# A change to a kernel

A Trainium2 kernel in raw Bass. Each change is traced through the code before it is run; then its result is given, and at the end why.

## The inputs

From the reference program:

~~~python
kernel_name = 'mk_adaln_attn_ffn_d1_seqx_r8_685fd6'
~~~

The reference program's inputs, by name, type and shape:

~~~text
x: float32 [128, 32, 256]
cond_2048: float32 [128, 256]
L0_cond_W_ih: float32 [256, 768]
L0_cond_W_hh: float32 [256, 768]
L0_cond_b_ih: float32 [768]
L0_cond_b_hh: float32 [768]
L0_attn_Wq: float32 [256, 256]
L0_attn_bq: float32 [256]
L0_attn_Wk: float32 [256, 256]
L0_attn_bk: float32 [256]
L0_attn_Wv: float32 [256, 256]
L0_attn_bv: float32 [256]
L0_attn_Wo: float32 [256, 256]
L0_attn_bo: float32 [256]
L0_cond2_coupling: float32 [256, 256]
L0_cond2_bias: float32 [256]
L0_ffn_w_gate: float32 [832, 256]
L0_ffn_w_up: float32 [832, 256]
L0_ffn_w_down: float32 [256, 832]
~~~

## The kernel

This version passes the check below. Parts that the changes do not touch are left out, as marked.

~~~python
from contextlib import ExitStack
import concourse.bass as bass
from concourse import mybir
F32 = mybir.dt.float32
BF16 = mybir.dt.bfloat16
ALU = mybir.AluOpType
ACT = mybir.ActivationFunctionType
X = mybir.AxisListType.X
T = 32
B = 128
NI = 832
NK = 7
DT = 0.01
EPSILON = 0.08
ALPHA = 0.7
BETA = 0.8
CLAMP = 20.0
MAGIC = 12582912.0
TINY = 1e-5
class Engine:
    def __init__(self, name, sem):
        self.name, self.sem, self.count, self.todo, self.seen = name, sem, 0, [], {}
    def __call__(self, make, *waits, inc=True):
        need = []
        for w in waits:
            if w is not None and self.seen.get(id(w[0]), 0) < w[1]:
                self.seen[id(w[0])] = w[1]
# ... lines 28 to 32 left out
    def run(self, eng):
        for make, need, inc in self.todo:
            for sem, value in need:
                eng.wait_ge(sem, value)
            ins = make(eng)
            if inc:
                ins.then_inc(self.sem, 1)
def build(nc, xT, condT, wih, whh, bih, bhh, wq, wk, wv, wo, bqkvo, coupT, cbias, wgT, wuT, wdT, out):
# ... lines 41 to 43 left out
    A = K1 * BETA
    SH = ALPHA / BETA
    with ExitStack() as ctx:
        def sb(name, shape, dt=F32):
            return ctx.enter_context(nc.sbuf_tensor(name, shape, dt))
        def sem(name):
            return ctx.enter_context(nc.semaphore(name))
        PS = ctx.enter_context(nc.psum_tensor("PS", [128, 8, 512], F32))
        x_s = sb("x_s", [128, 2, T * B])
        h_s = sb("h_s", [128, 2, T * B])
        q_s = sb("q_s", [128, 2, T * B])
        k_s = sb("k_s", [128, 2, T * B])
        x1n = k_s[:, :, :].rearrange("p c n -> p (c n)").rearrange("p (t d) -> p t d", d=256)
        cond = sb("cond", [128, 2, B])
        wrk = sb("wrk", [128, 4864])
        coup = sb("coup", [128, 2, 256])
        wo_s = sb("wo_s", [128, 2, 256])
        wqkv = sb("wqkv", [128, 3, 2, 256])
        bi = sb("bi", [128, 6])
        bh = sb("bh", [128, 6])
        bg = sb("bg", [128, 6])
        ba = sb("ba", [128, 4, 2])
        cb = sb("cb", [128, 2])
        ident = sb("ident", [128, 128])
        identb = sb("identb", [128, 128], BF16)
        ones = sb("ones", [128, 128])
        wg_q = sb("wg_q", [128, 2, NI], BF16)
        wu_q = sb("wu_q", [128, 2, NI], BF16)
        wd_q = sb("wd_q", [128, NK, 256], BF16)
        wsum = sb("wsum", [128, 4])
        wmean = sb("wmean", [128, 4])
        wscale = sb("wscale", [128, 4])
        big = sb("big", [128, 9216])
        s_pe, s_act, s_dve, s_pool = sem("s_pe"), sem("s_act"), sem("s_dve"), sem("s_pool")
        PE, AC, DV, PO = (Engine("tensor", s_pe), Engine("scalar", s_act),
                          Engine("vector", s_dve), Engine("gpsimd", s_pool))
        SP = Engine("sync", None)
        dma_sems = []
        def load(dst, src, *waits):
            s = sem(f"ld{len(dma_sems)}")
            dma_sems.append(s)
            SP(lambda e: e.dma_start(dst, src).then_inc(s, 16), *waits, inc=False)
            return (s, 16)
        kp = lambda d: d.rearrange("(k p) n -> p k n", p=128)
        xv = xT.rearrange("(k p) t b -> p k t b", p=128)
        whh_s = wrk[:, 0:1536].rearrange("p (k n) -> p k n", k=2)
        wih_s = wrk[:, 1536:3072].rearrange("p (k n) -> p k n", k=2)
        l_wih = load(wih_s, kp(wih))
        l_x = []
        def load_x(n):
            dst = x_s[:, :, n * 512:(n + 1) * 512].rearrange("p k (t b) -> p k t b", b=B)
            l_x.append([load(dst[:, k], xv[:, k, 4 * n:4 * n + 4, :]) for k in range(2)])
        load_x(0)
        l_bi, l_bh = load(bi[:, :], bih), load(bh[:, :], bhh)
        l_whh = load(whh_s, kp(whh))
        l_cond = load(cond[:, :, :], kp(condT))
        l_ba = load(ba[:, :, :], bqkvo)
        l_wqkv = [load(wqkv[:, i], kp(w)) for i, w in enumerate((wq, wk, wv))]
        load_x(1)
        wstage = wrk[:, 3072:3072 + 2 * NI]
        l_wg = load(wstage.rearrange("p (k n) -> p k n", k=2), kp(wgT))
        for n in range(2, 8):
            load_x(n)
        l_wo = load(wo_s[:, :, :], kp(wo))
        l_coup = load(coup[:, :, :], kp(coupT))
        l_cb = load(cb[:, :], cbias)
        t_o = PO(lambda e: e.memset(ones[:, :], 1.0))
        t_i = PO(lambda e: e.memset(ident[:, :], 0.0))
        t_id = PO(lambda e: e.affine_select(out=ident[:, :], in_=ident[:, :], compare_op=ALU.not_equal, fill=1.0,
                                            base=0, pattern=[[-1, 128]], channel_multiplier=1), t_i)
        t_idb = PO(lambda e: e.tensor_copy(identb[:, :], ident[:, :]), t_id)
        t_bg = DV(lambda e: e.tensor_tensor(bg[:, 0:4], bi[:, 0:4], bh[:, 0:4], ALU.add), l_bi, l_bh)
        t_bg = DV(lambda e: e.tensor_copy(bg[:, 4:6], bi[:, 4:6]), l_bi)
        def quantise(i, src, dst, loaded, size):
            t = DV(lambda e: e.tensor_reduce(wsum[:, i:i + 1], src, X, ALU.add, apply_absolute_value=True), loaded)
            t = PE(lambda e: e.matmul(PS[:, 7, i:i + 1], ones[:, :], wsum[:, i:i + 1], start=True, stop=True), t, t_o)
            t = DV(lambda e: e.tensor_scalar(wmean[:, i:i + 1], PS[:, 7, i:i + 1], 1.0 / size, TINY,
                                             ALU.mult, ALU.max), t)
            t = DV(lambda e: e.reciprocal(wscale[:, i:i + 1], wmean[:, i:i + 1]), t)
            t2 = DV(lambda e: e.tensor_scalar(dst, src, wscale[:, i:i + 1], 0.5, ALU.mult, ALU.is_gt), t)
            t1 = DV(lambda e: e.tensor_scalar(src, src, wscale[:, i:i + 1], -0.5, ALU.mult, ALU.is_lt), t2)
            return DV(lambda e: e.tensor_tensor(dst, dst, src, ALU.subtract), t1)
        gi = big[:, 0:6144].rearrange("p (r m n) -> p r m n", r=2, m=6)
        g_ar, g_r, g_u, g_v, g_n, g_az, g_z, g_o, g_zh, g_a, g_h0, g_h1 = (
            big[:, 6144 + 256 * i:6144 + 256 * (i + 1)] for i in range(12))
        bulk_free = [None] * 4
        bulk_n = [0]
        def bulk(weight, moving, evacuate, *waits):
            slot = bulk_n[0] % 4
            bulk_n[0] += 1
            bank = 3 + slot
            for k in range(2):
                t = PE(lambda e, k=k: e.matmul(PS[:, bank, :], weight(k), moving(k), start=k == 0, stop=k == 1),
                       bulk_free[slot], *waits, inc=k == 1)
            def later():
                bulk_free[slot] = evacuate(PS[:, bank, :], t)
                return bulk_free[slot]
            return later
        t_gi = {}
        gi_read = [None, None]
        def gi_unit(n, m):
            later = bulk(lambda k: wih_s[:, k, m * 128:(m + 1) * 128], lambda k: x_s[:, k, n * 512:(n + 1) * 512],
                           lambda p, t: AC(lambda e: e.activation(gi[:, n % 2, m, :], p, ACT.Identity,
                                                                  bias=bg[:, m:m + 1]), t, t_bg, gi_read[n % 2]),
                           l_wih, *l_x[n])
            def evac():
                t_gi[n] = later()
            return evac
        t_h = {}
        def qk_unit(n, i):
            w, m = divmod(i, 2)
            dst = (q_s, k_s)[w][:, m, :].rearrange("p (b t) -> p b t", t=T)[:, :, 4 * n:4 * n + 4]
            return bulk(lambda k: wqkv[:, w, k, m * 128:(m + 1) * 128], lambda k: hb[:, k, :, 4 * n:4 * n + 4],
                        lambda p, t: AC(lambda e: e.activation(dst, p.rearrange("p (b t) -> p b t", t=4),
                                                               ACT.Identity, bias=ba[:, w, m:m + 1]), t, l_ba),
                        l_wqkv[w], t_h[4 * n + 3])
        for m in range(6):
            gi_unit(0, m)()
        hprev = lambda k: cond[:, k, :]
        hfull = cond[:, :, :]
        tk_prev = t_wz = None
        hb = h_s[:, :, :].rearrange("p k (b t) -> p k b t", t=T)
        t_hp = l_cond
        t_ar = t_az = t_u = None
        PR, PN, PZ = PS[:, 0, 0:256], PS[:, 1, 0:256], PS[:, 2, 0:256]
        two = lambda a: a.rearrange("p (m n) -> p m n", m=2)
        t_oz = None
        fill = []
        t_qk = None
        for t in range(T):
            n, col = t // 4, (t % 4) * B
            gis = gi[:, n % 2, :, col:col + B]
            tk = {}
            for name, bank, m0, free in (("r", 0, 0, t_ar), ("n", 1, 4, t_u), ("z", 2, 2, t_az)):
                for m in range(2):
                    for k in range(2):
                        tk[name] = PE(lambda e, bank=bank, m=m, m0=m0, k=k, hp=hprev: e.matmul(
                            PS[:, bank, m * 128:(m + 1) * 128], whh_s[:, k, (m0 + m) * 128:(m0 + m + 1) * 128],
                            hp(k), start=k == 0, stop=k == 1), free, t_hp, l_whh, inc=(m, k) == (1, 1))
            if t % 4 == 0:
                fill = [(gi_unit, n + 1, m) for m in range(6)] if n < 7 else []
                if n > 0:
                    fill = [f for i in range(4) for f in fill[i * 3 // 2:(i + 1) * 3 // 2] + [(qk_unit, n - 1, i)]]
            share = -(-len(fill) // (4 - t % 4))
            evacs = [f(*a) for f, *a in fill[:share]]
            fill = fill[share:]
            t_ar = DV(lambda e, g=gis: e.tensor_tensor(two(g_ar), two(PR), g[:, 0:2], ALU.add), tk["r"], t_gi[n])
            t_r = AC(lambda e: e.activation(g_r, g_ar, ACT.Sigmoid), t_ar)
# ... lines 192 to 195 left out
            t_v = DV(lambda e, g=gis: e.tensor_tensor(two(g_v), two(g_u), g[:, 4:6], ALU.add), t_u)
            t_n = AC(lambda e: e.activation(g_n, g_v, ACT.Tanh), t_v)
# ... lines 198 to 202 left out
            t_a = DV(lambda e: e.tensor_tensor(g_a, g_n, g_o, ALU.mult), t_n, t_oz)
            hnew = two((g_h0, g_h1)[t % 2])
            t_hp = DV(lambda e, hn=hnew: e.tensor_tensor(hn, two(g_a), two(g_zh), ALU.add), t_a, t_zh,
# ... lines 206 to 208 left out
            hprev = lambda k, hn=hnew: hn[:, k]
# ... lines 210 to 212 left out
            if t == 4:
                t_wg = quantise(0, wstage, wg_q[:, :, :].rearrange("p k n -> p (k n)"),
                                l_wg, NI * 256)
                l_wu = load(wstage.rearrange("p (k n) -> p k n", k=2), kp(wuT), t_wg)
            if t == 8:
                t_wu = quantise(1, wstage, wu_q[:, :, :].rearrange("p k n -> p (k n)"),
                                l_wu, NI * 256)
            if t == 8:
                wdst = wrk[:, 3072:3072 + 1792]
                t_wz = DV(lambda e: e.memset(wrk[64:128, 3072 + 1536:3072 + 1792], 0.0), t_wu)
                wdv = wdst.rearrange("p (k n) -> p k n", k=NK)
                l_wd = [load(wdv[:, 0:6], wdT[0:768, :].rearrange("(k p) n -> p k n", p=128), t_wu),
                        load(wdv[0:64, 6], wdT[768:832, :], t_wu)]
            if t == 13:
                DV(lambda e: e.tensor_scalar(wsum[:, 3:4], wsum[:, 0:1], 1.0, None, ALU.mult), t_wz, l_wd[0], l_wd[1])
                t_wd = quantise(2, wdst, wd_q[:, :, :].rearrange("p k n -> p (k n)"), l_wd[0], NI * 256)
        for i in range(4):
            t_qk = qk_unit(7, i)()
        Vs = [big[:, 1024 * r:1024 * (r + 1)].rearrange("p (g n) -> p g n", g=4) for r in range(2)]
        PT = [big[:, 2048 + 2048 * r:4096 + 2048 * r].rearrange("p (u n) -> p u n", u=16) for r in range(2)]
# ... lines 233 to 235 left out
        t_old = [t_hp, gi_read[0], gi_read[1], t_oz, t_h[T - 1]]
# ... lines 237 to 241 left out
        a_S, a_V, a_Vp, a_sc, a_sm, a_e, a_p, a_PT, a_pv, a_F, a_o = ({} for _ in range(11))
        def unit(g, hd):
            return (hd % 2) * 8 + g * 2 + hd // 2
        def a_scores(i):
            for g in range(4):
                for hd in range(4):
                    a, kk, cc, u = 64 * (hd % 2), hd // 2, (4 * i + g) * 128, unit(g, hd)
                    a_S[i] = PE(lambda e, a=a, kk=kk, cc=cc, u=u: e.matmul(
                        PS[:, u // 4, u % 4 * 128:(u % 4 + 1) * 128], q_s[a:a + 64, kk, cc:cc + 128],
                        k_s[a:a + 64, kk, cc:cc + 128], start=True, stop=True),
                        t_qk, t_az, bulk_free[0], a_sc.get(i - 1), inc=hd == 3 and g == 3)
        def a_values(i, hf):
            for g in (2 * hf, 2 * hf + 1):
                for k in range(2):
                    r = PE(lambda e, k=k, g=g: e.matmul(
                        PS[:, 4, (g % 2) * 256:(g % 2) * 256 + 256], h_s[:, k, (4 * i + g) * 128:(4 * i + g + 1) * 128],
                        wqkv[:, 2, k, :], start=k == 0, stop=k == 1), a_V.get("free"), t_h[T - 1], bulk_free[1],
                        l_wqkv[2], inc=k == 1)
            a_Vp[i, hf] = r
        def a_keep_values(i, hf):
            a_V["free"] = a_V[i] = AC(lambda e: e.activation(
                Vs[i % 2][:, 2 * hf:2 * hf + 2, :].rearrange("p g n -> p (g n)"), PS[:, 4, :], ACT.Copy),
                a_Vp[i, hf], a_pv.get(i - 2), *t_old)
        def a_keep_scores(i):
            for r in quads:
                a_sc[i] = AC(lambda e, r=r: e.activation(Sc[r], banks[r, :, r], ACT.Copy, scale=0.5),
                             a_S[i], a_sm.get(i - 1), *t_old)
        def a_maximum(i):
            r = DV(lambda e: e.tensor_reduce(mx, Sc, X, ALU.max), a_sc[i], *t_old)
            a_sm[i] = DV(lambda e: e.tensor_tensor(Sm, Sc, bc(mx), ALU.subtract), r, a_e.get(i - 1))
        def a_exp(i):
            a_e[i] = AC(lambda e: e.activation(Ee, Sm, ACT.Exp), a_sm[i], a_p.get(i - 1))
        def a_normal(i):
            r = DV(lambda e: e.tensor_reduce(sm, Ee, X, ALU.add), a_e[i])
            r = DV(lambda e: e.reciprocal(ri, sm), r)
            a_p[i] = DV(lambda e: e.tensor_tensor(Pn, Ee, bc(ri), ALU.mult), r)
        def a_turn(i):
            for r in quads:
                a_PT[i] = DV(lambda e, r=r: e.transpose(PT[i % 2][r, :, r], Pn[r, :, :]), a_p[i], t_zero[i % 2],
                             a_pv.get(i - 2))
        def a_feats(i):
            for g in range(4):
                for hd in range(4):
                    a, off = 64 * (hd % 2), ((g % 2) * 2 + hd // 2) * 128
                    a_pv[i] = PE(lambda e, a=a, g=g, hd=hd, off=off: e.matmul(
                        PS[a:a + 64, 5 + g // 2, off:off + 128], Vs[i % 2][:, g, hd * 64:(hd + 1) * 64],
                        PT[i % 2][:, unit(g, hd), :], start=True, stop=True),
                        a_PT[i], a_V[i], a_F.get(i - 1), bulk_free[2], bulk_free[3], inc=hd == 3 and g == 3)
        def a_keep_feats(i):
            for kk in range(2):
                a_F[i] = AC(lambda e, kk=kk: e.activation(
                    q_s[:, kk, i * 512:(i + 1) * 512].rearrange("p (g n) -> p g n", g=4), feats[:, :, kk, :],
                    ACT.Identity, bias=ba[:, 2, kk:kk + 1]), a_pv[i], a_S[i])
        def a_project(i, m):
            for k in range(2):
                r = PE(lambda e, k=k: e.matmul(
                    PS[:, 7, :], wo_s[:, k, m * 128:(m + 1) * 128], q_s[:, k, i * 512:(i + 1) * 512],
                    start=k == 0, stop=k == 1), a_F[i], a_o.get("free"), l_wo, t_wd, inc=k == 1)
            a_o[i, m] = r
        def a_add(i, m):
            xd = x_s[:, m, :].rearrange("p (t b) -> p t b", b=B)[:, :, 16 * i:16 * i + 16]
            a_o["free"] = DV(lambda e: e.scalar_tensor_tensor(
                xd, PS[:, 7, :].rearrange("p (b t) -> p t b", t=T), ba[:, 3, m:m + 1], xd,
                ALU.add, ALU.add), a_o[i, m])
        for i in range(10):
# ... lines 307 to 312 left out
            if now:
# ... lines 314 to 318 left out
                a_keep_values(i, 1)
# ... lines 320 to 331 left out
        t_x1 = a_o["free"]
        t_cb = DV(lambda e: e.tensor_scalar(cb[:, :], cb[:, :], SH, None, ALU.subtract), l_cb)
        x1_bank, x1_done, t_dd = {}, {}, {}
        def x1_turn(n):
            bank = 2 + n % 4
            for j in range(4):
                r = PE(lambda e, j=j: e.transpose(
                    PS[:, bank, j * 128:(j + 1) * 128], x_s[:, j % 2, (2 * n + j // 2) * B:(2 * n + j // 2 + 1) * B],
                    ident[:, :]), t_x1, x1_bank.get(n % 4), t_id, a_sc[7], a_V[7], a_F[7], inc=j == 3)
            x1_done[n] = r
        def x1_keep(n):
            bank = 2 + n % 4
            dst = x1n[:, 2 * n:2 * n + 2, :].rearrange("p t d -> p (t d)")
            x1_bank[n % 4] = AC(lambda e: e.activation(dst, PS[:, bank, :], ACT.Copy), x1_done[n], a_S[7])
        def drive(n):
            for k in range(2):
                t_dd[n] = AC(lambda e, k=k: e.activation(
                    x_s[:, k, n * 512:(n + 1) * 512], x_s[:, k, n * 512:(n + 1) * 512], ACT.Identity,
                    bias=cb[:, k:k + 1]), t_cb, x1_done[2 * n + 1])
# ... lines 351 to 353 left out
        for n in (0, 1):
            x1_keep(n)
        def PQ(make, *waits):
            return PO(make, *waits, (s_pool, PO.count))
        pos = [0]
        h_all = h_s[:, :, :].rearrange("p k n -> p (k n)")
        def take(n):
            if pos[0] < 8192 < pos[0] + n:
                pos[0] = 8192
            a, at = (h_all, pos[0]) if pos[0] < 8192 else (big, pos[0] - 8192)
            pos[0] += n
            return a[:, at:at + n]
# ... lines 366 to 371 left out
        G = [take(256) for _ in range(2)]
# ... lines 373 to 388 left out
        assert pos[0] <= 8192 + 9216
# ... lines 390 to 393 left out
        t_old = (s_act, AC.count)
        t_mag = DV(lambda e: e.memset(mag, MAGIC), t_old, (s_pe, PE.count))
        for dst, f in ((cA, c), (cB, 2 * c), (cC, c / 3)):
            t_cp = DV(lambda e, dst=dst, f=f: e.tensor_scalar(dst, coup[:, :, :], f, None, ALU.mult), l_coup, t_mag)
# ... lines 398 to 404 left out
        L = {}
        F = [{} for _ in range(T)]
        def scales(src, base, w0, n, ready, keep):
            col = lambda i, n=1: sm_[:, base + i:base + i + n]
            t = {}
            def biggest():
                t[0] = DV(lambda e: e.tensor_reduce(col(0), src, X, ALU.max, apply_absolute_value=True), ready())
            def inverse():
                t[1] = DV(lambda e: e.tensor_scalar(col(0), col(0), TINY, 1.0 / 127.0, ALU.max, ALU.mult), t[0])
            def scale():
                t[2] = DV(lambda e: e.reciprocal(col(1), col(0)), t[1])
            def factors():
                t[3] = DV(lambda e: e.tensor_scalar(col(2, n), wmean[:, w0:w0 + n], col(0), None, ALU.mult), t[1])
                keep(t[0], t[2], t[3])
# ... lines 419 to 423 left out
        def f_turn_q(t):
            for k in range(2):
                r = PE(lambda e, k=k: e.transpose(pq[:, k * 128:(k + 1) * 128], qn[t % 3][:, k * 128:(k + 1) * 128],
                                                  ident[:, :]), F[t]["q"], L.get("qf"), L.get("qiT"), inc=k == 1)
            L["b6"] = L["qn", t % 3] = r
        def f_scale_q(t):
            def keep(read, s1, d1):
                F[t]["s1"], F[t]["d1"] = s1, d1
            b6 = L["b6"]
            parts = scales(pq, 4 * (t % 4), 0, 2, lambda: b6, keep)
            def biggest():
                parts[0]()
                L["sc"] = (s_dve, DV.count)
            return [biggest] + parts[1:]
        def f_mult_q(t):
            L["qf"] = F[t]["qf"] = AC(lambda e: e.activation(
                qf, pq, ACT.Identity, scale=sm_[:, 4 * (t % 4) + 1:4 * (t % 4) + 2], bias=mag[:, 0:1]),
                F[t]["s1"], t_mag, L.get("qi"), L["b6"])
        def f_round_q(t):
            L["qi"] = F[t]["qi"] = DV(lambda e: e.tensor_scalar(qi, qf, MAGIC, None, ALU.subtract), F[t]["qf"],
                                      L.get("qiTp"))
        def f_turn_qi(t):
            for k in range(2):
                r = PE(lambda e, k=k: e.transpose(pqi[:, k * 128:(k + 1) * 128], qi[:, k * 128:(k + 1) * 128],
                                                  identb[:, :]), F[t]["qi"], L["qf"], L["sc"], t_idb, inc=k == 1)
            L["b6"] = L["qiTp"] = r
        def f_keep_qi(t):
            L["qiT"] = F[t]["qiT"] = AC(lambda e: e.activation(
                qiT[t % 2], pqi.rearrange("p (k n) -> p k n", k=2), ACT.Copy), L["b6"], L.get("sc"),
                L.get(("up", t % 2)))
        def f_gate(t):
            for s in range(2):
                for k in range(2):
                    r = PE(lambda e, s=s, k=k: e.matmul(pg[:, s], qiT[t % 2][:, k, :],
                                                        wg_q[:, k, s * 416:(s + 1) * 416],
                                                        start=k == 0, stop=k == 1),
                           F[t]["qiT"], L.get("sg"), x1_bank[0], x1_bank[1], inc=(s, k) == (1, 1))
            F[t]["g"] = r
        def f_silu(t):
            L["sg"] = F[t]["sg"] = AC(lambda e: e.activation(
                half(sg), pg, ACT.Silu, scale=sm_[:, 4 * (t % 4) + 2:4 * (t % 4) + 3]), F[t]["g"], F[t]["d1"],
                L.get("hN"))
        def f_up(t):
            for s in range(2):
                for k in range(2):
                    r = PE(lambda e, s=s, k=k: e.matmul(pu[:, s], qiT[t % 2][:, k, :],
                                                        wu_q[:, k, s * 416:(s + 1) * 416],
                                                        start=k == 0, stop=k == 1),
                           F[t]["qiT"], L.get("hN"), x1_bank[2], x1_bank[3], inc=(s, k) == (1, 1))
            F[t]["u"] = L["up", t % 2] = r
        def f_mult_h(t):
            L["hN"] = F[t]["hN"] = DV(lambda e: e.scalar_tensor_tensor(
                half(hN), pu, sm_[:, 4 * (t % 4) + 3:4 * (t % 4) + 4], half(sg), ALU.mult, ALU.mult),
                F[t]["u"], F[t]["sg"], L.get("hf"))
        def f_scale_h(t):
            def keep(read, s2, d2):
                F[t]["s2"], F[t]["d2"] = s2, d2
            return scales(hN, 16 + 4 * (t % 4), 2, 1, lambda: F[t]["hN"], keep)
        def f_mult_hs(t):
            L["hf"] = F[t]["hf"] = AC(lambda e: e.activation(
                hf, hN, ACT.Identity, scale=sm_[:, 17 + 4 * (t % 4):18 + 4 * (t % 4)], bias=mag[:, 0:1]),
                F[t]["s2"], L.get("hq"))
        def f_round_h(t):
            L["hq"] = F[t]["hq"] = AC(lambda e: e.activation(hq, hf, ACT.Copy, bias=-MAGIC), F[t]["hf"],
                                      L.get("hqTp"))
        def f_turn_h(t):
            for k in range(NK):
                n = min(128, NI - k * 128)
                r = PE(lambda e, k=k, n=n: e.transpose(ph[0:n, k * 128:(k + 1) * 128], hq[:, k * 128:k * 128 + n],
                                                       identb[:, :]), F[t]["hq"], L.get("o"), inc=k == NK - 1)
            F[t]["hqTp"] = L["hqTp"] = r
        def f_keep_h(t):
            AC(lambda e: e.activation(hqT[:, 0:6, :], ph[:, 0:768].rearrange("p (k n) -> p k n", k=6), ACT.Copy),
               F[t]["hqTp"], L.get("down"))
            F[t]["hqT"] = AC(lambda e: e.activation(hqT[0:64, 6, :], ph[0:64, 768:896], ACT.Copy))
        def f_down(t):
            for k in range(NK):
                n = min(128, NI - k * 128)
                r = PE(lambda e, k=k, n=n: e.matmul(po, hqT[0:n, k, :], wd_q[0:n, k, :],
                                                    start=k == 0, stop=k == NK - 1), F[t]["hqT"], inc=k == NK - 1)
            F[t]["down"] = L["down"] = r
        def f_out(t):
            o = ob[t % 2]
            L["o"] = DV(lambda e: e.scalar_tensor_tensor(o, po, sm_[:, 18 + 4 * (t % 4):19 + 4 * (t % 4)],
                                                         x1n[:, t, :], ALU.mult, ALU.add),
                        F[t]["down"], F[t]["d2"], L.get(("out", t % 2)))
            SP(lambda e: e.dma_start(out[:, t, :], o).then_inc(s_out[t % 2], 16), L["o"], inc=False)
            L["out", t % 2] = (s_out[t % 2], 16 * (t // 2 + 1))
        s_out = [sem("s_out0"), sem("s_out1")]
        PLAN = {"v": {1: f_scale_q, 4: f_round_q, 10: f_mult_h, 11: f_scale_h, 17: f_out},
                "a": {2: f_mult_q, 6: f_keep_qi, 8: f_silu, 12: f_mult_hs, 13: f_round_h, 15: f_keep_h},
                "p": {0: f_turn_q, 5: f_turn_qi, 7: f_gate, 9: f_up, 14: f_turn_h, 16: f_down}}
        def fillers(engine, slot, among=()):
            mine = []
            for k in sorted(PLAN[engine], reverse=True):
# ... lines 519 to 530 left out
        R = {}
        for t in range(T):
# ... lines 533 to 535 left out
            for s in range(4):
# ... lines 537 to 545 left out
                V = {}
                def stt(name, out, x, f, y, *waits, op=ALU.mult, then=ALU.add):
                    def go():
                        V[name] = DV(lambda e: e.scalar_tensor_tensor(out, x, f, y, op, then),
                                     *[w() if callable(w) else w for w in waits])
                    return go
                sub = 3.0 if s < 3 else 3.0 + 3.0 / c
# ... lines 553 to 562 left out
                    def clip_p(px=px):
                        V["p"] = DV(lambda e: e.tensor_scalar(px, pz, CLAMP - SH, -CLAMP - SH, ALU.min, ALU.max),
                                    R["qp", (t - 1) % 3], V["pz"])
# ... lines 566 to 577 left out
                else:
                    bases = [("Z", Z, t_Z), ("q3", qs[1], t_q3)]
                def add(m, i, n, w, x, *waits):
                    return PE(lambda e: e.matmul(PS[:, m, 0:128], w, x[:, 0:128], start=i == 0, stop=i == n - 1),
                              *waits, ps_read[m] if i == 0 else None, inc=i == n - 1)
                cm = lambda a, m: a[:, m * 128:(m + 1) * 128]
                n = 2 + len(bases)
# ... lines 585 to 618 left out
                if s == 1:
                    t_q3 = nt[1]
                def linear(dst, x, f, y, *waits):
                    r = PQ(lambda e: e.tensor_scalar(s3, x, f, 0.0, ALU.mult, ALU.add), *waits)
                    return r, PQ(lambda e: e.tensor_tensor(dst, s3, y, ALU.add))
                if s == 0:
# ... lines 625 to 652 left out
        for slot in range(4 * T, 4 * T + 18):
            for engine in "vap":
                fillers(engine, slot)
        SP(lambda e: e.wait_ge(s_out[0], 16 * 16), inc=False)
        SP(lambda e: e.wait_ge(s_out[1], 16 * 16), inc=False)
        block = ctx.enter_context(nc.Block())
        for E in (PE, AC, DV, PO, SP):
            def body(eng, E=E):
                E.run(eng)
            {"tensor": block.tensor, "scalar": block.scalar, "vector": block.vector, "gpsimd": block.gpsimd,
             "sync": block.sync}[E.name](body)
def kernel(x, cond_2048, L0_cond_W_ih, L0_cond_W_hh, L0_cond_b_ih, L0_cond_b_hh, L0_attn_Wq, L0_attn_bq,
# ... lines 665 to 670 left out
    def cols(b):
        return np.asarray(b).reshape(-1, 128).T
# ... lines 673 to 685 left out
    args = [nc.dram_tensor(k, v.shape, mb.dt.from_np(v.dtype), kind="ExternalInput").ap() for k, v in arrays.items()]
    out = nc.dram_tensor("out", (128, 32, 256), mb.dt.float32, kind="ExternalOutput").ap()
# ... lines 688 to 691 left out
~~~

## The check

Each version is built for the chip and then run in the instruction-level simulator with its race detector on. The run must end, and the outputs must be finite and agree with the reference within bounds. A version can fail by a data race, a semaphore race, a deadlock, NaN or inf, wrong values, a read of memory that it has not written, or a refusal by the build. The simulator fills memory that was never written with NaN and refuses most reads of bytes that still belong to an earlier tile.

## Change 1, to the kernel above

~~~diff
--- before.py
+++ after.py
@@ -3,6 +3,7 @@
 from concourse import mybir
 F32 = mybir.dt.float32
 BF16 = mybir.dt.bfloat16
+F32R = mybir.dt.float32r
 ALU = mybir.AluOpType
 ACT = mybir.ActivationFunctionType
 X = mybir.AxisListType.X
@@ -55,10 +56,9 @@
         k_s = sb("k_s", [128, 2, T * B])
         x1n = k_s[:, :, :].rearrange("p c n -> p (c n)").rearrange("p (t d) -> p t d", d=256)
         cond = sb("cond", [128, 2, B])
-        wrk = sb("wrk", [128, 4864])
-        coup = sb("coup", [128, 2, 256])
-        wo_s = sb("wo_s", [128, 2, 256])
-        wqkv = sb("wqkv", [128, 3, 2, 256])
+        wrk = sb("wrk", [128, 1536])
+        wv_s = sb("wv_s", [128, 2, 256])
+        part = sb("part", [128, 9216])
         bi = sb("bi", [128, 6])
         bh = sb("bh", [128, 6])
         bg = sb("bg", [128, 6])
@@ -67,13 +67,10 @@
         ident = sb("ident", [128, 128])
         identb = sb("identb", [128, 128], BF16)
         ones = sb("ones", [128, 128])
-        wg_q = sb("wg_q", [128, 2, NI], BF16)
-        wu_q = sb("wu_q", [128, 2, NI], BF16)
-        wd_q = sb("wd_q", [128, NK, 256], BF16)
         wsum = sb("wsum", [128, 4])
         wmean = sb("wmean", [128, 4])
         wscale = sb("wscale", [128, 4])
-        big = sb("big", [128, 9216])
+        big = sb("big", [128, 8256])
         s_pe, s_act, s_dve, s_pool = sem("s_pe"), sem("s_act"), sem("s_dve"), sem("s_pool")
         PE, AC, DV, PO = (Engine("tensor", s_pe), Engine("scalar", s_act),
                           Engine("vector", s_dve), Engine("gpsimd", s_pool))
@@ -86,27 +83,33 @@
             return (s, 16)
         kp = lambda d: d.rearrange("(k p) n -> p k n", p=128)
         xv = xT.rearrange("(k p) t b -> p k t b", p=128)
-        whh_s = wrk[:, 0:1536].rearrange("p (k n) -> p k n", k=2)
-        wih_s = wrk[:, 1536:3072].rearrange("p (k n) -> p k n", k=2)
+        halves = lambda a: a.rearrange("p (k n) -> p k n", k=2)
+        whh_s = halves(wrk[:, :])
+        wih_s = halves(k_s[:, 0, 0:1536])
+        wqk_s = k_s[:, 1, 0:1024].rearrange("p (w k n) -> p w k n", w=2, k=2)
         l_wih = load(wih_s, kp(wih))
         l_x = []
-        def load_x(n):
+        def load_x(n, *waits):
             dst = x_s[:, :, n * 512:(n + 1) * 512].rearrange("p k (t b) -> p k t b", b=B)
-            l_x.append([load(dst[:, k], xv[:, k, 4 * n:4 * n + 4, :]) for k in range(2)])
-        load_x(0)
+            return [load(dst[:, k], xv[:, k, 4 * n:4 * n + 4, :], *waits) for k in range(2)]
+        l_x.append(load_x(0))
         l_bi, l_bh = load(bi[:, :], bih), load(bh[:, :], bhh)
         l_whh = load(whh_s, kp(whh))
         l_cond = load(cond[:, :, :], kp(condT))
         l_ba = load(ba[:, :, :], bqkvo)
-        l_wqkv = [load(wqkv[:, i], kp(w)) for i, w in enumerate((wq, wk, wv))]
-        load_x(1)
-        wstage = wrk[:, 3072:3072 + 2 * NI]
-        l_wg = load(wstage.rearrange("p (k n) -> p k n", k=2), kp(wgT))
+        l_wqk = [load(wqk_s[:, i], kp(w)) for i, w in enumerate((wq, wk))]
+        l_wv = load(wv_s[:, :, :], kp(wv))
+        l_x.append(load_x(1))
         for n in range(2, 8):
-            load_x(n)
-        l_wo = load(wo_s[:, :, :], kp(wo))
-        l_coup = load(coup[:, :, :], kp(coupT))
+            l_x.append(load_x(n))
         l_cb = load(cb[:, :], cbias)
+        raw = lambda a: a.bitcast(F32R)
+        wo_s = halves(wrk[:, 832:1344])
+        coup = halves(h_s[:, 0, 832:1344])
+        wg_q = halves(wrk[:, 0:832].bitcast(BF16))
+        wu_q = halves(h_s[:, 0, 0:832].bitcast(BF16))
+        wd_q = h_s[:, 0, 1344:2240].bitcast(BF16).rearrange("p (k n) -> p k n", k=NK)
+        stages = [k_s[:, 0, 0:1792], k_s[:, 1, 0:1792], h_s[:, 1, 0:1792]]
         t_o = PO(lambda e: e.memset(ones[:, :], 1.0))
         t_i = PO(lambda e: e.memset(ident[:, :], 0.0))
         t_id = PO(lambda e: e.affine_select(out=ident[:, :], in_=ident[:, :], compare_op=ALU.not_equal, fill=1.0,
@@ -114,51 +117,95 @@
         t_idb = PO(lambda e: e.tensor_copy(identb[:, :], ident[:, :]), t_id)
         t_bg = DV(lambda e: e.tensor_tensor(bg[:, 0:4], bi[:, 0:4], bh[:, 0:4], ALU.add), l_bi, l_bh)
         t_bg = DV(lambda e: e.tensor_copy(bg[:, 4:6], bi[:, 4:6]), l_bi)
-        def quantise(i, src, dst, loaded, size):
-            t = DV(lambda e: e.tensor_reduce(wsum[:, i:i + 1], src, X, ALU.add, apply_absolute_value=True), loaded)
-            t = PE(lambda e: e.matmul(PS[:, 7, i:i + 1], ones[:, :], wsum[:, i:i + 1], start=True, stop=True), t, t_o)
-            t = DV(lambda e: e.tensor_scalar(wmean[:, i:i + 1], PS[:, 7, i:i + 1], 1.0 / size, TINY,
-                                             ALU.mult, ALU.max), t)
-            t = DV(lambda e: e.reciprocal(wscale[:, i:i + 1], wmean[:, i:i + 1]), t)
-            t2 = DV(lambda e: e.tensor_scalar(dst, src, wscale[:, i:i + 1], 0.5, ALU.mult, ALU.is_gt), t)
-            t1 = DV(lambda e: e.tensor_scalar(src, src, wscale[:, i:i + 1], -0.5, ALU.mult, ALU.is_lt), t2)
-            return DV(lambda e: e.tensor_tensor(dst, dst, src, ALU.subtract), t1)
-        gi = big[:, 0:6144].rearrange("p (r m n) -> p r m n", r=2, m=6)
-        g_ar, g_r, g_u, g_v, g_n, g_az, g_z, g_o, g_zh, g_a, g_h0, g_h1 = (
-            big[:, 6144 + 256 * i:6144 + 256 * (i + 1)] for i in range(12))
-        bulk_free = [None] * 4
+        a_o = {}
+        def quantise(i, src, dst, free, *loaded):
+            t = {}
+            def mean():
+                r = DV(lambda e: e.tensor_reduce(wsum[:, i:i + 1], src, X, ALU.add, apply_absolute_value=True),
+                       *loaded)
+                t[0] = PE(lambda e: e.matmul(PS[:, 7, i:i + 1], ones[:, :], wsum[:, i:i + 1], start=True, stop=True),
+                          r, t_o, a_o.get("free"))
+                a_o["free"] = t[0]
+            def scale():
+                a_o["free"] = r = DV(lambda e: e.tensor_scalar(wmean[:, i:i + 1], PS[:, 7, i:i + 1],
+                                                               1.0 / (NI * 256), TINY, ALU.mult, ALU.max), t[0])
+                r = DV(lambda e: e.reciprocal(wscale[:, i:i + 1], wmean[:, i:i + 1]), r)
+                t[1] = DV(lambda e: e.tensor_scalar(dst, src, wscale[:, i:i + 1], 0.5, ALU.mult, ALU.is_gt), r, free())
+            def lower():
+                t[2] = DV(lambda e: e.tensor_scalar(src, src, wscale[:, i:i + 1], -0.5, ALU.mult, ALU.is_lt), t[1])
+            def difference():
+                t_wq[i] = DV(lambda e: e.tensor_tensor(dst, dst, src, ALU.subtract), t[2])
+            return [mean, scale, lower, difference]
+        t_wq = {}
+        gi = big[:, 0:3072].rearrange("p (r m n) -> p r m n", r=2, m=6)
+        g_r, g_u, g_az, g_z, g_o, g_zh, g_h0, g_h1 = (
+            big[:, 3072 + 256 * i:3328 + 256 * i] for i in range(8))
+        wih_hi, wih_lo = (halves(part[:, 1536 * i:1536 * (i + 1)]) for i in range(2))
+        wqk_hi, wqk_lo = (part[:, 3072 + 1024 * i:4096 + 1024 * i].rearrange("p (w k n) -> p w k n", w=2, k=2)
+                          for i in range(2))
+        x_hi, x_lo = ([halves(part[:, at + 512 * r:at + 512 * (r + 1)]) for r in range(2)] for at in (5120, 6144))
+        h_hi, h_lo = ([halves(part[:, at + 512 * r:at + 512 * (r + 1)]) for r in range(2)] for at in (7168, 8192))
+        bulk_free = [None] * 5
         bulk_n = [0]
-        def bulk(weight, moving, evacuate, *waits):
-            slot = bulk_n[0] % 4
+        def bulk(passes, n, evacuate, *waits):
+            slot = bulk_n[0] % 5
             bulk_n[0] += 1
-            bank = 3 + slot
-            for k in range(2):
-                t = PE(lambda e, k=k: e.matmul(PS[:, bank, :], weight(k), moving(k), start=k == 0, stop=k == 1),
-                       bulk_free[slot], *waits, inc=k == 1)
+            p = PS[:, 3 + slot, 0:n]
+            for i, (weight, moving) in enumerate(passes):
+                t = PE(lambda e, i=i, w=weight, x=moving: e.matmul(p, w, x, start=i == 0, stop=i == len(passes) - 1),
+                       bulk_free[slot], *waits, inc=i == len(passes) - 1)
             def later():
-                bulk_free[slot] = evacuate(PS[:, bank, :], t)
+                bulk_free[slot] = evacuate(p, t)
                 return bulk_free[slot]
-            return later
-        t_gi = {}
+            return later, t
+        t_gi, t_xs, x_read = {}, {}, {}
         gi_read = [None, None]
+        def split_x(n, c0, size, hi_engine, lo_engine):
+            xs = x_s[:, :, n * 256 + c0:n * 256 + c0 + size]
+            hi, lo = (a[n % 2][:, :, c0:c0 + size] for a in (x_hi, x_lo))
+            if hi_engine is AC:
+                r = AC(lambda e: e.activation(raw(hi), xs, ACT.Copy), *l_x[n // 2], x_read.get(n - 2))
+            else:
+                r = hi_engine(lambda e: e.tensor_copy(raw(hi), xs), *l_x[n // 2], x_read.get(n - 2))
+            t_xs[n] = lo_engine(lambda e: e.tensor_tensor(raw(lo), xs, hi, ALU.subtract), r)
         def gi_unit(n, m):
-            later = bulk(lambda k: wih_s[:, k, m * 128:(m + 1) * 128], lambda k: x_s[:, k, n * 512:(n + 1) * 512],
-                           lambda p, t: AC(lambda e: e.activation(gi[:, n % 2, m, :], p, ACT.Identity,
-                                                                  bias=bg[:, m:m + 1]), t, t_bg, gi_read[n % 2]),
-                           l_wih, *l_x[n])
+            ms, ns = slice(m * 128, (m + 1) * 128), slice(n * 256, (n + 1) * 256)
+            if n == 0:
+                passes = [(wih_s[:, k, ms], x_s[:, k, ns]) for k in range(2)]
+                waits = [l_wih, *l_x[0]]
+            else:
+                passes = [(raw(w[:, k, ms]), raw(x[:, k, :])) for k in range(2)
+                          for w, x in ((wih_lo, x_hi[n % 2]), (wih_hi, x_lo[n % 2]), (wih_hi, x_hi[n % 2]))]
+                waits = [t_wih, t_xs[n]]
+            later, x_read[n] = bulk(passes, 256,
+                                    lambda p, t: AC(lambda e: e.activation(gi[:, n % 2, m, :], p, ACT.Identity,
+                                                                           bias=bg[:, m:m + 1]),
+                                                    t, t_bg, gi_read[n % 2]), *waits)
             def evac():
                 t_gi[n] = later()
             return evac
         t_h = {}
-        def qk_unit(n, i):
+        h_read = {}
+        def qk_unit(j, i):
             w, m = divmod(i, 2)
-            dst = (q_s, k_s)[w][:, m, :].rearrange("p (b t) -> p b t", t=T)[:, :, 4 * n:4 * n + 4]
-            return bulk(lambda k: wqkv[:, w, k, m * 128:(m + 1) * 128], lambda k: hb[:, k, :, 4 * n:4 * n + 4],
-                        lambda p, t: AC(lambda e: e.activation(dst, p.rearrange("p (b t) -> p b t", t=4),
-                                                               ACT.Identity, bias=ba[:, w, m:m + 1]), t, l_ba),
-                        l_wqkv[w], t_h[4 * n + 3])
+            ms = slice(m * 128, (m + 1) * 128)
+            dst = (q_s, k_s)[w][:, m, :].rearrange("p (b t) -> p t b", t=T)[:, 2 * j:2 * j + 2, :]
+            lo, hi = h_lo[j % 2], h_hi[j % 2]
+            passes = [(raw(a[:, k, ms]), raw(x[:, k, :])) for k in range(2)
+                      for a, x in ((wqk_lo[:, w], hi), (wqk_hi[:, w], lo), (wqk_hi[:, w], hi))]
+            later, h_read[j] = bulk(passes, 256,
+                                    lambda p, t: AC(lambda e: e.activation(dst, p.rearrange("p (t b) -> p t b", t=2),
+                                                                           ACT.Identity, bias=ba[:, w, m:m + 1]),
+                                                    t, l_ba), t_wqk, t_hs[2 * j + 1])
+            return later
+        t_wh = DV(lambda e: e.tensor_copy(raw(wih_hi), wih_s), l_wih)
         for m in range(6):
             gi_unit(0, m)()
+        split_x(1, 0, 256, DV, DV)
+        t_wih = DV(lambda e: e.tensor_tensor(raw(wih_lo), wih_s, wih_hi, ALU.subtract), t_wh)
+        r = DV(lambda e: e.tensor_copy(raw(wqk_hi), wqk_s), *l_wqk)
+        t_wqk = DV(lambda e: e.tensor_tensor(raw(wqk_lo), wqk_s, wqk_hi, ALU.subtract), r)
+        t_hs = {}
         hprev = lambda k: cond[:, k, :]
         hfull = cond[:, :, :]
         tk_prev = t_wz = None
@@ -168,10 +215,9 @@
         PR, PN, PZ = PS[:, 0, 0:256], PS[:, 1, 0:256], PS[:, 2, 0:256]
         two = lambda a: a.rearrange("p (m n) -> p m n", m=2)
         t_oz = None
-        fill = []
         t_qk = None
         for t in range(T):
-            n, col = t // 4, (t % 4) * B
+            n, col = t // 2, t % 2 * B
             gis = gi[:, n % 2, :, col:col + B]
             tk = {}
             for name, bank, m0, free in (("r", 0, 0, t_ar), ("n", 1, 4, t_u), ("z", 2, 2, t_az)):
@@ -180,66 +226,57 @@
                         tk[name] = PE(lambda e, bank=bank, m=m, m0=m0, k=k, hp=hprev: e.matmul(
                             PS[:, bank, m * 128:(m + 1) * 128], whh_s[:, k, (m0 + m) * 128:(m0 + m + 1) * 128],
                             hp(k), start=k == 0, stop=k == 1), free, t_hp, l_whh, inc=(m, k) == (1, 1))
-            if t % 4 == 0:
-                fill = [(gi_unit, n + 1, m) for m in range(6)] if n < 7 else []
+            if t % 2 == 0:
+                left = [(gi_unit, n + 1, m) for m in range(6)] if n < 15 else []
                 if n > 0:
-                    fill = [f for i in range(4) for f in fill[i * 3 // 2:(i + 1) * 3 // 2] + [(qk_unit, n - 1, i)]]
-            share = -(-len(fill) // (4 - t % 4))
-            evacs = [f(*a) for f, *a in fill[:share]]
-            fill = fill[share:]
-            t_ar = DV(lambda e, g=gis: e.tensor_tensor(two(g_ar), two(PR), g[:, 0:2], ALU.add), tk["r"], t_gi[n])
-            t_r = AC(lambda e: e.activation(g_r, g_ar, ACT.Sigmoid), t_ar)
+                    left = [f for i in range(4) for f in left[i * 3 // 2:(i + 1) * 3 // 2] + [(qk_unit, n - 1, i)]]
+                fill, left = left[:(len(left) + 1) // 2], left[(len(left) + 1) // 2:]
+            else:
+                fill = left
+            evacs = [f(*a) for f, *a in fill]
+            t_ar = DV(lambda e, g=gis: e.tensor_tensor(two(g_r), two(PR), g[:, 0:2], ALU.add), tk["r"], t_gi[n])
+            t_r = AC(lambda e: e.activation(g_r, g_r, ACT.Sigmoid), t_ar)
             for m in range(2):
                 t_u = DV(lambda e, m=m: e.scalar_tensor_tensor(
                     g_u[:, m * 128:(m + 1) * 128], PN[:, m * 128:(m + 1) * 128], bh[:, 4 + m:5 + m],
                     g_r[:, m * 128:(m + 1) * 128], ALU.add, ALU.mult), t_r, tk["n"])
-            t_v = DV(lambda e, g=gis: e.tensor_tensor(two(g_v), two(g_u), g[:, 4:6], ALU.add), t_u)
-            t_n = AC(lambda e: e.activation(g_n, g_v, ACT.Tanh), t_v)
+            t_v = DV(lambda e, g=gis: e.tensor_tensor(two(g_u), two(g_u), g[:, 4:6], ALU.add), t_u)
+            t_n = AC(lambda e: e.activation(g_u, g_u, ACT.Tanh), t_v)
             t_az = DV(lambda e, g=gis: e.tensor_tensor(two(g_az), two(PZ), g[:, 2:4], ALU.add), tk["z"], t_oz)
             gi_read[n % 2] = t_az
             t_z = AC(lambda e: e.activation(g_z, g_az, ACT.Sigmoid), t_az)
             t_oz = AC(lambda e: e.activation(g_o, g_az, ACT.Sigmoid, scale=-1.0), t_az)
             t_zh = PO(lambda e, hf=hfull: e.tensor_tensor(two(g_zh), two(g_z), hf, ALU.mult), t_z, t_hp)
-            t_a = DV(lambda e: e.tensor_tensor(g_a, g_n, g_o, ALU.mult), t_n, t_oz)
+            t_a = DV(lambda e: e.tensor_tensor(g_u, g_u, g_o, ALU.mult), t_n, t_oz)
             hnew = two((g_h0, g_h1)[t % 2])
-            t_hp = DV(lambda e, hn=hnew: e.tensor_tensor(hn, two(g_a), two(g_zh), ALU.add), t_a, t_zh,
+            t_hp = DV(lambda e, hn=hnew: e.tensor_tensor(hn, two(g_u), two(g_zh), ALU.add), t_a, t_zh,
                       t_h.get(t - 2), tk_prev)
             tk_prev = tk["z"]
             t_h[t] = PO(lambda e, hn=hnew, t=t: e.tensor_copy(hb[:, :, :, t], hn), t_hp)
+            hi, lo = (a[t // 2 % 2][:, :, t % 2 * B:(t % 2 + 1) * B] for a in (h_hi, h_lo))
+            r = AC(lambda e, hn=hnew, hi=hi: e.activation(raw(hi), hn, ACT.Copy), t_hp, h_read.get(t // 2 - 2))
+            t_hs[t] = PO(lambda e, hn=hnew, hi=hi, lo=lo: e.tensor_tensor(raw(lo), hn, hi, ALU.subtract), r)
             hprev = lambda k, hn=hnew: hn[:, k]
             hfull = hnew
             for f in evacs:
                 t_qk = f() or t_qk
-            if t == 4:
-                t_wg = quantise(0, wstage, wg_q[:, :, :].rearrange("p k n -> p (k n)"),
-                                l_wg, NI * 256)
-                l_wu = load(wstage.rearrange("p (k n) -> p k n", k=2), kp(wuT), t_wg)
-            if t == 8:
-                t_wu = quantise(1, wstage, wu_q[:, :, :].rearrange("p k n -> p (k n)"),
-                                l_wu, NI * 256)
-            if t == 8:
-                wdst = wrk[:, 3072:3072 + 1792]
-                t_wz = DV(lambda e: e.memset(wrk[64:128, 3072 + 1536:3072 + 1792], 0.0), t_wu)
-                wdv = wdst.rearrange("p (k n) -> p k n", k=NK)
-                l_wd = [load(wdv[:, 0:6], wdT[0:768, :].rearrange("(k p) n -> p k n", p=128), t_wu),
-                        load(wdv[0:64, 6], wdT[768:832, :], t_wu)]
-            if t == 13:
-                DV(lambda e: e.tensor_scalar(wsum[:, 3:4], wsum[:, 0:1], 1.0, None, ALU.mult), t_wz, l_wd[0], l_wd[1])
-                t_wd = quantise(2, wdst, wd_q[:, :, :].rearrange("p k n -> p (k n)"), l_wd[0], NI * 256)
+            if n < 14:
+                split_x(n + 2, t % 2 * B, B, AC, PO)
         for i in range(4):
-            t_qk = qk_unit(7, i)()
+            t_qk = qk_unit(15, i)()
+        l_wo = load(wo_s, kp(wo), tk["z"])
         Vs = [big[:, 1024 * r:1024 * (r + 1)].rearrange("p (g n) -> p g n", g=4) for r in range(2)]
         PT = [big[:, 2048 + 2048 * r:4096 + 2048 * r].rearrange("p (u n) -> p u n", u=16) for r in range(2)]
         Sc, Sm, Ee, Pn = (big[:, 6144 + 512 * i:6656 + 512 * i].rearrange("p (u n) -> p u n", u=16)
                           for i in range(4))
         mx, sm, ri = (big[:, 8192 + 16 * i:8208 + 16 * i] for i in range(3))
-        t_old = [t_hp, gi_read[0], gi_read[1], t_oz, t_h[T - 1]]
+        t_old = [t_hp, gi_read[0], gi_read[1], t_oz, t_h[T - 1], t_hs[T - 1], h_read[15]]
         t_zero = [PO(lambda e, r=r: e.memset(PT[r][:, :, :], 0.0), *t_old) for r in range(2)]
         banks = PS[:, 0:4, :].rearrange("p g n -> p (g n)").rearrange("p (u n) -> p u n", u=16)
         feats = PS[:, 5:7, :].rearrange("p g n -> p (g n)").rearrange("p (g k n) -> p g k n", g=4, k=2)
         bc = lambda v: v.rearrange("p (u o) -> p u o", o=1).broadcast_to([128, 16, 32])
         quads = [slice(32 * j, 32 * j + 32) for j in range(4)]
-        a_S, a_V, a_Vp, a_sc, a_sm, a_e, a_p, a_PT, a_pv, a_F, a_o = ({} for _ in range(11))
+        a_S, a_V, a_Vp, a_sc, a_sm, a_e, a_p, a_PT, a_pv, a_F = ({} for _ in range(10))
         def unit(g, hd):
             return (hd % 2) * 8 + g * 2 + hd // 2
         def a_scores(i):
@@ -255,8 +292,8 @@
                 for k in range(2):
                     r = PE(lambda e, k=k, g=g: e.matmul(
                         PS[:, 4, (g % 2) * 256:(g % 2) * 256 + 256], h_s[:, k, (4 * i + g) * 128:(4 * i + g + 1) * 128],
-                        wqkv[:, 2, k, :], start=k == 0, stop=k == 1), a_V.get("free"), t_h[T - 1], bulk_free[1],
-                        l_wqkv[2], inc=k == 1)
+                        wv_s[:, k, :], start=k == 0, stop=k == 1), a_V.get("free"), t_h[T - 1], bulk_free[1],
+                        l_wv, inc=k == 1)
             a_Vp[i, hf] = r
         def a_keep_values(i, hf):
             a_V["free"] = a_V[i] = AC(lambda e: e.activation(
@@ -296,13 +333,18 @@
             for k in range(2):
                 r = PE(lambda e, k=k: e.matmul(
                     PS[:, 7, :], wo_s[:, k, m * 128:(m + 1) * 128], q_s[:, k, i * 512:(i + 1) * 512],
-                    start=k == 0, stop=k == 1), a_F[i], a_o.get("free"), l_wo, t_wd, inc=k == 1)
+                    start=k == 0, stop=k == 1), a_F[i], a_o.get("free"), bulk_free[4], l_wo, inc=k == 1)
             a_o[i, m] = r
+        a_add_last = [None]
         def a_add(i, m):
             xd = x_s[:, m, :].rearrange("p (t b) -> p t b", b=B)[:, :, 16 * i:16 * i + 16]
-            a_o["free"] = DV(lambda e: e.scalar_tensor_tensor(
+            a_add_last[0] = a_o["free"] = DV(lambda e: e.scalar_tensor_tensor(
                 xd, PS[:, 7, :].rearrange("p (b t) -> p t b", t=T), ba[:, 3, m:m + 1], xd,
                 ALU.add, ALU.add), a_o[i, m])
+        steps = []
+        def step():
+            if steps:
+                steps.pop(0)()
         for i in range(10):
             now, one, two_ = i < 8, 0 <= i - 1 < 8, 0 <= i - 2 < 8
             if now:
@@ -316,6 +358,7 @@
                 a_values(i, 1)
                 a_maximum(i)
                 a_exp(i)
+                step()
                 a_keep_values(i, 1)
             if two_:
                 a_add(i - 2, 0)
@@ -329,7 +372,22 @@
             if one:
                 a_feats(i - 1)
                 a_keep_feats(i - 1)
-        t_x1 = a_o["free"]
+            step()
+            if i == 3:
+                l_coup = load(coup, kp(coupT), a_Vp[3, 1])
+                part_of = lambda a: halves(a[:, 0:2 * NI])
+                l_w = [load(part_of(stages[0]), kp(wgT), a_S[3]), load(part_of(stages[1]), kp(wuT), a_S[3])]
+                wdv = stages[2].rearrange("p (k n) -> p k n", k=NK)
+                l_wd = [load(wdv[:, 0:6], wdT[0:768, :].rearrange("(k p) n -> p k n", p=128), a_Vp[3, 1]),
+                        load(wdv[0:64, 6], wdT[768:832, :], a_Vp[3, 1])]
+                t_wz = DV(lambda e: e.memset(stages[2][64:128, 1536:1792], 0.0), a_Vp[3, 1])
+                flat = lambda a: a.rearrange("p k n -> p (k n)")
+                steps = (quantise(0, stages[0][:, 0:2 * NI], flat(wg_q), lambda: tk["z"], l_w[0]) +
+                         quantise(1, stages[1][:, 0:2 * NI], flat(wu_q), lambda: a_Vp[3, 1], l_w[1]) +
+                         quantise(2, stages[2], flat(wd_q), lambda: a_Vp[4, 1], t_wz, *l_wd))
+        t_x1 = a_add_last[0]
+        while steps:
+            step()
         t_cb = DV(lambda e: e.tensor_scalar(cb[:, :], cb[:, :], SH, None, ALU.subtract), l_cb)
         x1_bank, x1_done, t_dd = {}, {}, {}
         def x1_turn(n):
@@ -342,7 +400,7 @@
         def x1_keep(n):
             bank = 2 + n % 4
             dst = x1n[:, 2 * n:2 * n + 2, :].rearrange("p t d -> p (t d)")
-            x1_bank[n % 4] = AC(lambda e: e.activation(dst, PS[:, bank, :], ACT.Copy), x1_done[n], a_S[7])
+            x1_bank[n % 4] = AC(lambda e: e.activation(dst, PS[:, bank, :], ACT.Copy), x1_done[n], a_S[7], t_wq[0], t_wq[1])
         def drive(n):
             for k in range(2):
                 t_dd[n] = AC(lambda e, k=k: e.activation(
@@ -356,13 +414,17 @@
         def PQ(make, *waits):
             return PO(make, *waits, (s_pool, PO.count))
         pos = [0]
-        h_all = h_s[:, :, :].rearrange("p k n -> p (k n)")
+        areas = [q_s[:, :, :].rearrange("p k n -> p (k n)"),
+                 h_s[:, :, :].rearrange("p k n -> p (k n)")[:, 2240:8192], big[:, :]]
+        sizes = [8192, 5952, 8256]
         def take(n):
-            if pos[0] < 8192 < pos[0] + n:
-                pos[0] = 8192
-            a, at = (h_all, pos[0]) if pos[0] < 8192 else (big, pos[0] - 8192)
+            if pos[0] + n > sizes[0]:
+                areas.pop(0)
+                sizes.pop(0)
+                pos[0] = 0
+            at = pos[0]
             pos[0] += n
-            return a[:, at:at + n]
+            return areas[0][:, at:at + n]
         qn = [take(256) for _ in range(3)]
         pn = [take(256) for _ in range(2)]
         qs = [take(256) for _ in range(3)]
@@ -386,7 +448,6 @@
         qiT = [take(128).bitcast(BF16).rearrange("p (k n) -> p k n", k=2) for _ in range(2)]
         hq = take(NI // 2).bitcast(BF16)
         hqT = take(NK * 64).bitcast(BF16).rearrange("p (k n) -> p k n", k=NK)
-        assert pos[0] <= 8192 + 9216
         n2 = 1 - A + A * A
         pc = 1 - (A / 3) * (1 + 2 * (1 - A) + 2 * n2 + (1 - 2 * A * n2))
         qc = (K1 / 3) - (A / 3) * (2 * K1 - 2 * A * K1 + 2 * A * A * K1)
@@ -394,7 +455,7 @@
         t_old = (s_act, AC.count)
         t_mag = DV(lambda e: e.memset(mag, MAGIC), t_old, (s_pe, PE.count))
         for dst, f in ((cA, c), (cB, 2 * c), (cC, c / 3)):
-            t_cp = DV(lambda e, dst=dst, f=f: e.tensor_scalar(dst, coup[:, :, :], f, None, ALU.mult), l_coup, t_mag)
+            t_cp = DV(lambda e, dst=dst, f=f: e.tensor_scalar(dst, coup, f, None, ALU.mult), l_coup, t_mag)
         for name, f in (("q2", -2 * c * K1), ("Z", -1 / 3), ("q3", (2 - 2 * c * K1) / 3)):
             t_cp = DV(lambda e, name=name, f=f: e.tensor_scalar(idents[name], ident[:, :], f, None, ALU.mult), t_id)
         condf = cond[:, :, :].rearrange("p k n -> p (k n)")
~~~

### Trace

1. The diff in order.
 - `F32R` is added. `wrk` shrinks to 1536 columns; `coup`, `wo_s`, `wqkv` and the quantised weights lose their own tensors; `wv_s` and `part` appear; `big` becomes 8256.
 - `wih_s` and `wqk_s` now sit in `k_s`. `wo_s` and `wg_q` go into `wrk`; `coup`, `wu_q` and `wd_q` into `h_s`; staging into `k_s` and `h_s`.
 - `quantise` becomes four closures that share `a_o["free"]` and PSUM bank 7.
 - `bulk` has five slots, banks 3 to 7, and takes lists of passes. `split_x`, `h_hi` and `h_lo` feed float32r matmuls.
 - The recurrence steps `n` every 2 time steps and works in place on `g_r` and `g_u`.
 - `a_project` waits on `bulk_free[4]`; `step()` is called at two places in the attention loop; loads are issued at `i == 3`; `x1_keep` waits on `t_wq`; `take` walks three areas.

2. Space, in bytes per partition. Four 8192-column tensors take 131072, `wrk` 6144, `wv_s` 2048, `part` 36864, `big` 33024, `cond` 1024, `ident` 512, `identb` 256, `ones` 512 and the small ones about 160. The total is 211616. The Trainium skill's page "SBUF — State Buffer" gives about 208 KiB usable, so the printed tensors fit, by about 1,200.

3. Does a K evacuation overwrite `wih_s` or `wqk_s` too early? `wih_s` is read by `gi_unit(0, m)`, `t_wh` and `t_wih`; `wqk_s` by the two DV instructions that end in `t_wqk`. The first `qk_unit(0, i)` matmul waits on `t_wqk`, later on DV than all those reads, and comes after the `gi_unit(0)` matmuls on PE. The evacuation waits on that matmul. Closed.

4. Rings for x. At t=0 and t=1, `split_x(2, ...)` writes `x_hi[0]` after `x_read.get(0)`. At t=2, `gi_unit(2, m)` waits on `t_xs[2]`, the PO write of t=1. At t=27 (n=13) `split_x(15)` writes slot 1 after `x_read[13]`, which was emitted by t=25. The low half waits on the high half. Closed.

5. Rings for h. At t=4 the AC write into `h_hi[0]` waits on `h_read.get(0)`, whose final unit was emitted at t=3. `qk_unit(j)` waits on `t_hs[2j+1]`. The columns are in (t b) order and the destination view is "p t b", so values land correctly. For n=15, `qk_unit(14, ...)` is split two and two, and `qk_unit(15)` follows the loop. Closed.

6. `gi` holds 2*6*256 = 3072 columns. The evacuation for n+1 waits on `gi_read[(n+1) % 2]`, set by the last `t_az` of n-1, the last DV reader. In place, `t_r` waits on `t_ar`, `t_u` on `t_r`, and the next `t_ar` waits on `tk["r"]`, whose matmuls wait on `t_hp`, which comes after `t_u` on DV. Closed.

7. The reused regions. `load(wo_s, ..., tk["z"])` waits for the last `whh_s` matmul. Stages 0 and 1 cover `k_s` columns 0..1791 and wait on `a_S[3]`; score reads up to i=3 cover 0..2047 and later ones start at 2048. `wd_q` reaches column 2239 of `h_s`, and its free wait is `a_Vp[4, 1]`, the last of iteration 4's value matmuls, whose reads cover 2048..2559. Closed.

8. Bank 7 is now shared by projections and `mean`. When does `mean` run? `steps` is filled at the end of i=3, after that iteration's `step()`. So the first closure, `mean` of weight 0, runs at the mid-iteration `step()` of i=4, between `a_exp(4)` and `a_keep_values(4, 1)`. `scale` runs at the end of i=4, `lower` and `difference` in i=5, and `mean` of weight 1 mid i=6.

9. Is a projection live in bank 7 there? Some loop lines are left out, but the printed dependencies fix the order. `a_add(i - 2, 0)` evaluates `a_o[i, m]` at build, so `a_project(2, 0)` must be emitted before it. `a_project(2, 0)` evaluates `a_F[2]`, set by `a_keep_feats(2)`, the last call before the closing `step()` of iteration 3. The mid `step()` is separated from `a_add(2, 0)` only by `a_keep_values(4, 1)` and `if two_:`. So `a_project(2, 0)` precedes `mean`, and `a_add(2, 0)` follows it.

10. Which waits stand between them? `mean` emits a DV reduce, then a PE matmul into `PS[:, 7, 0:1]` waiting on `r, t_o, a_o.get("free")`. That "free" is still the add for the projection before `a_project(2, 0)`, not `a_add(2, 0)`. `a_add(2, 0)` reads `PS[:, 7, :]` on DV and waits only on `a_o[2, 0]`, a PE count before the new matmul. `mean` replaces `a_o["free"]` with `t[0]`, but `a_add` does not read that entry; it overwrites it.

11. Could something transitive order them? The matmul depends on the reduce, earlier on DV than `a_add(2, 0)`. The add depends on the projection, earlier on PE than the matmul. No DV instruction lies between reduce and add, so no hidden wait fits there. Neither reaches the other: a PE write of column 0 of bank 7 runs unordered with a DV read of all 512 columns, over 128 partitions. The Trainium skill's page "PSUM — Partial Sum Buffer" says two engines on one bank and quadrant at once collide, even at different columns.

12. Further damage. `a_add(2, 0)` sets `a_o["free"]` to itself, so the next projection, `a_project(2, 1)`, does not wait for `scale` to have read the mean. If that projection lies in the rest of the iteration, `scale` reads a projection value as the weight mean. Even under a lucky schedule column 0 of the projection is replaced when `mean` goes first. Values are wrong too, but the unordered pair is already present at this point. The same pattern repeats for weight 1 at i=6.

13. The remaining places. `bulk_free[4]` guards the first projections against the last bulk use of bank 7. `x1_keep` waits on `t_wq[0]` and `t_wq[1]` before overwriting the stages in `k_s`. `t_mag` waits for all AC and PE counts before the reused areas are filled. The Trainium skill does not say whether float32r outputs from PO and AC are restricted, so a small chance of a refusal remains.

14. Weighing: the bank 7 pair in iteration 4 is unordered on every schedule and is met before any output comparison. Wrong values rank second and a build refusal third. The forecast is a data race between the weight-mean matmul and the residual add that reads bank 7.

Verdict before the run: it fails with a data race (chance of passing: 4 in 100).

### Result

The version failed with a data race.

~~~text
PsumBankConflict: PSUM bank conflict (core 0): PE WRITE(PS) and the earlier DVE READ(PS) both use PSUM bank 7, partitions 0-31, and nothing orders them: the earlier instruction is DVE instruction #277 and engine PE is only synchronized with DVE instructions through #276.
Prior Instruction I-6995 : DVE TensorScalarPtr wait:S[s_pe]>=287 out=[dt.float32@x_s_set+32:[[8192, 128], [128, 32], [1, 16]]] in=[dt.float32@PS_set+3584:[[4096, 128], [1, 32], [32, 16]], dt.float32@ba_set+6:[[8, 128], [1, 1]], dt.float32@x_s_set+32:[[8192, 128], [128, 32], [1, 16]]] op0=AluOpType.add reverse0=False op1=AluOpType.add reverse1=False apply_transpose=False is_tensor_scalar_addr=False is_scalar_tensor_tensor=True is_tensor_tensor_scan=False negate_second_output=False  update:S[s_dve]++1
Current Instruction I-1811 :  PE Matmult wait:S[s_dve]>=276 out=[dt.float32@PS_set+3584:[[4096, 128], [1, 1]]] in=[dt.float32@wsum_set:[[4, 128], [1, 1]], dt.float32@ones_set:[[128, 128], [1, 128]]] start_tensor_calc=True stop_tensor_calc=True tile_size=(128, 128) tile_position=(0, 0)  update:S[s_pe]++1
~~~

## Trying a fix

Step 10 found it: the PE `Matmult` waits for 276 on `s_dve`, while `a_add(2, 0)` is DVE instruction #277 on bank 7. A repair must open and close each use of bank 7 between projections, which also cures step 12's missing wait for `scale`.

~~~diff
--- before.py
+++ after.py
@@ -122,12 +122,11 @@
             t = {}
             def mean():
-                r = DV(lambda e: e.tensor_reduce(wsum[:, i:i + 1], src, X, ALU.add, apply_absolute_value=True),
-                       *loaded)
-                t[0] = PE(lambda e: e.matmul(PS[:, 7, i:i + 1], ones[:, :], wsum[:, i:i + 1], start=True, stop=True),
-                          r, t_o, a_o.get("free"))
-                a_o["free"] = t[0]
+                t[0] = DV(lambda e: e.tensor_reduce(wsum[:, i:i + 1], src, X, ALU.add, apply_absolute_value=True),
+                          *loaded)
             def scale():
+                r = PE(lambda e: e.matmul(PS[:, 7, i:i + 1], ones[:, :], wsum[:, i:i + 1], start=True, stop=True),
+                       t[0], t_o, a_o.get("free"))
                 a_o["free"] = r = DV(lambda e: e.tensor_scalar(wmean[:, i:i + 1], PS[:, 7, i:i + 1],
-                                                               1.0 / (NI * 256), TINY, ALU.mult, ALU.max), t[0])
+                                                               1.0 / (NI * 256), TINY, ALU.mult, ALU.max), r)
                 r = DV(lambda e: e.reciprocal(wscale[:, i:i + 1], wmean[:, i:i + 1]), r)
                 t[1] = DV(lambda e: e.tensor_scalar(dst, src, wscale[:, i:i + 1], 0.5, ALU.mult, ALU.is_gt), r, free())
~~~

`scale` now holds both the matmul and the read of bank 7. It runs at the closing `step()` of i=4, 6 and 9, after both adds of that iteration, and after i=4 and 6 the next projection waits for it through `a_o["free"]`. The number of closures is unchanged, and no space is added. The main risk is a second fault behind the first, in left-out lines of the last phase or in float32r accuracy; the printed waits show none. Chance of passing: 77 in 100.

The patched version passed the check.

The run confirms that nothing unordered is left at bank 7; the patched version was not run on a chip. The patch cures the fault for all three weights by emitting each mean's matmul in `scale`, directly before the DV read of its result. That the second add precedes the closing `step()` in each iteration rests on left-out lines, which the pass bears out. The code shows no other place to mend.

## Why change 1 failed

The deciding rule is the ordering of two engines on one PSUM bank, which the Trainium skill's page "PSUM — Partial Sum Buffer" supports: on one bank and quadrant at once they collide, even at different columns. A chip would be harmed when they overlap, and an early matmul also replaces column 0 before the add reads it. Before the change, the means used bank 7 during the recurrence, `bulk` kept to banks 3 to 6, and `a_project` waited on `t_wd`.

The trace in hindsight. The forecast was right. Steps 9 to 11 decided it, and they hold. For weights 0 and 1, step 12's "Values are wrong too" rests on left-out lines for the place of `a_project(i - 2, 1)`, and otherwise on timing. The trace did not follow weight 2, where the printed lines are enough: `mean` ran at the closing `step()` of i=8, right after `a_keep_feats(7)`, so `a_project(7, 0)` overwrote the mean and `scale` read bank 7 only after `a_add(7, 0)`. The run stopped before any value was compared. The patched version also closes that second path, since `scale` emits the mean's matmul directly before it reads the mean, with no projection between them. It keeps the layout and the float32r outputs, so the space sum of step 2 (211616 of about 212,800 bytes) and the refusal doubt of step 13 are settled for the build and simulator only.

To carry over. When an extra user is slipped into a PSUM bank shared through a "last reader" token, check that the token already names the reader of the result now in the bank, not one emitted later, and that the next writer waits for the extra user's own read.
